# A change to a kernel

A Trainium2 kernel in Tile for eight cores. Each change is traced through the code before it is run; then its result is given, and at the end why.

## The inputs

From the reference program:

~~~python
kernel_name = 'mk_flamingo_gated_d1_seqx_r4_7ec5dc'
~~~

The reference program's inputs, by name, type and shape, before any split over the cores:

~~~text
x: bfloat16 [32, 112, 256]
ctx_512: bfloat16 [32, 375, 128]
g_xattn: bfloat16 [1]
g_ffn: bfloat16 [1]
L0_xattn_Wq: bfloat16 [256, 256]
L0_xattn_bq: bfloat16 [256]
L0_xattn_Wk: bfloat16 [128, 256]
L0_xattn_bk: bfloat16 [256]
L0_xattn_Wv: bfloat16 [128, 256]
L0_xattn_bv: bfloat16 [256]
L0_xattn_Wo: bfloat16 [256, 256]
L0_xattn_bo: bfloat16 [256]
L0_ffn_Wg: bfloat16 [256, 8]
L0_ffn_W1: bfloat16 [8, 256, 1024]
L0_ffn_b1: bfloat16 [8, 1024]
L0_ffn_W2: bfloat16 [8, 1024, 256]
L0_ffn_b2: bfloat16 [8, 256]
~~~

## The kernel

This version passes the check below.

~~~python
import numpy as np
import ml_dtypes
import concourse.bass as bass
from concourse import mybir
from concourse.libnrt import CoreAddress, get_dma_mask_from_physical, logical_to_physical_core_id
dt = mybir.dt
AF = mybir.ActivationFunctionType
ALU = mybir.AluOpType
AX = mybir.AxisListType
BF, F32 = dt.bfloat16, dt.float32
ALL = ("core_a", "core_b", "hbm")
NB, LQ, LK, DM, DI, NH, DK = 4, 112, 375, 256, 128, 16, 16
KC = 125
NTOK, CAP, FF = 3584, 896, 1024
ROUNDS = 4
BIG = 8192.0
def input_shard_spec():
    return {
        "x": (ALL, None, None),
        "ctx_512": (ALL, None, None),
        "L0_ffn_W1": (ALL, None, None),
        "L0_ffn_b1": (ALL, None),
        "L0_ffn_W2": (ALL, None, None),
        "L0_ffn_b2": (ALL, None),
    }
def _tables():
    p = np.arange(128)
    bf = np.zeros((128, 704), np.float32)
    bf[:, 0:128] = np.eye(128)
    bf[:, 128:256] = np.arange(128)[None, :]
    bf[:, 256:384] = 1.0
    bf[:, 384:512] = -1.0 * (p[:, None] >= p[None, :])
    bf[:, 512:528] = -0.5 * ((p[:, None] % 16) == np.arange(16)[None, :])
    bf[:, 528:556] = np.arange(28)[None, :]
    bf[:, 576:592] = (p[:, None] % 16) == np.arange(16)[None, :]
    f = np.zeros((128, 160), np.float32)
    f[:, 0:128] = np.eye(128)
    f[:, 128] = p
    f[:, 129:136] = p[:, None] + 128.0 * np.arange(7)[None, :] + BIG + 0.5
    for k in range(ROUNDS):
        w = 2.0 / 33.0 ** (k + 1)
        f[:, 136 + 2 * k : 138 + 2 * k] = w
        f[:, 144 + 2 * k] = (p % 16 + 1) * w
        f[:, 145 + 2 * k] = (p % 16 + 17) * w
    for m in range(4):
        bf[:, 608 + m] = (p // 16) % 4 == m
    return bf.astype(ml_dtypes.bfloat16), f
def kernel(tc, ins, outs):
    nc = tc.nc
    v, a, g, t, sp = nc.vector, nc.scalar, nc.gpsimd, nc.tensor, nc.sync
    tb_np, tf_np = _tables()
    tb_d = nc.inline_tensor(tb_np, name="tabb")
    tf_d = nc.inline_tensor(tf_np, name="tabf")
    Hall = nc.dram_tensor("h_all", [NTOK, DM], BF)
    Dd = nc.dram_tensor("d_own", [NTOK, DM], BF)
    Hv = Hall[:, :].rearrange("(b r p) f -> r p b f", b=NB, r=8)
    Dv = Dd[:, :].rearrange("(b s p) f -> s p b f", b=NB, s=8)
    RG = [list(range(8))]
    with tc.sbuf_pool(name="sb", bufs=1) as sb, tc.psum_pool(name="ps", bufs=1) as ps:
        def S(shape, dtype, name, bufs=1):
            return sb.tile(shape, dtype, name=name, tag=name, bufs=bufs)
        def W(shape, dtype, name):
            return ps.tile(shape, dtype, name=name, tag="w", bufs=3)
        def W2(shape, dtype, name):
            return ps.tile(shape, dtype, name=name, tag="po", bufs=1)
        x_sb = S([LQ, NB, DM], BF, "x_sb")
        ctx = S([KC, 12, DI], BF, "ctx")
        wk = S([128, DM], BF, "wk")
        wv = S([128, DM], BF, "wv")
        wq = S([128, 2, DM], BF, "wq")
        wo = S([128, 2, DM], BF, "wo")
        tb = S([128, 704], BF, "tb")
        tf = S([128, 160], F32, "tf")
        wg = S([128, 2, 8], BF, "wg")
        bqc = S([128, 2], BF, "bqc")
        bvc = S([128, 2], BF, "bvc")
        bor = S([1, DM], BF, "bor")
        gg = S([128, 2], BF, "gg")
        w1 = S([128, 2, FF], BF, "w1")
        w2 = S([128, 8, DM], BF, "w2")
        b1c = S([128, 8], BF, "b1c")
        b2b = S([128, DM], BF, "b2b")
        zt = S([128, 1792], BF, "zt")
        vpad = S([KC, 12, NH, 32], BF, "vpad")
        eps = S([LQ, 1], F32, "eps")
        half = S([LQ, 1], F32, "half")
        phalf = S([128, 1], F32, "phalf")
        ctx_v = ins["ctx_512"][:, :, :].rearrange("b (c p) d -> p (b c) d", p=KC)
        x_v = ins["x"][:, :, :].rearrange("b p d -> p b d")
        sp.dma_start(x_sb[:, 0:1, :], x_v[:, 0:1, :])
        a.dma_start(ctx[:, 0:3, :], ctx_v[:, 0:3, :])
        sp.dma_start(tb[:, 0:128], tb_d[:, 0:128])
        a.dma_start(tb[:, 608:612], tb_d[:, 608:612])
        a.dma_start(wk[:], ins["L0_xattn_Wk"][:, :])
        a.dma_start(ctx[:, 3:12, :], ctx_v[:, 3:12, :])
        sp.dma_start(wq[:], ins["L0_xattn_Wq"][:, :].rearrange("(c p) n -> p c n", p=128))
        g.dma_start(bqc[:], ins["L0_xattn_bq"][:].rearrange("(c p) -> p c", p=128))
        sp.dma_start(tf[:], tf_d[:, :])
        sp.dma_start(x_sb[:, 1:4, :], x_v[:, 1:4, :])
        sp.dma_start(wv[:], ins["L0_xattn_Wv"][:, :])
        sp.dma_start(bvc[:], ins["L0_xattn_bv"][:].rearrange("(c p) -> p c", p=128))
        sp.dma_start(wo[:], ins["L0_xattn_Wo"][:, :].rearrange("(c p) n -> p c n", p=128))
        sp.dma_start(bor[:], ins["L0_xattn_bo"][:].rearrange("(o n) -> o n", o=1))
        sp.dma_start(gg[:, 0:1], ins["g_xattn"][:].rearrange("(o n) -> o n", o=1).broadcast_to([128, 1]))
        sp.dma_start(gg[:, 1:2], ins["g_ffn"][:].rearrange("(o n) -> o n", o=1).broadcast_to([128, 1]))
        sp.dma_start(tb[:, 128:608], tb_d[:, 128:608])
        sp.dma_start(wg[:], ins["L0_ffn_Wg"][:, :].rearrange("(c p) n -> p c n", p=128))
        ident, iota128 = tb[:, 0:128], tb[:, 128:256]
        onesm, ntri = tb[:, 256:384], tb[:, 384:512]
        maska, iota28 = tb[:, 512:528], tb[:, 528:556]
        maskj = tb[:, 576:592]
        identf = tf[:, 0:128]
        fin = S([LQ, NB, 8, DM], BF, "fin")
        L = S([128, NB, LQ], F32, "L")
        Lr = S([128, NB * LQ], F32, "Lr")
        Rcv = S([LQ, NB, 8, DM], BF, "Rcv")
        wu = S([128, 512], BF, "wu")
        v.memset(wu[:], 0.5)
        cm = tc.collective(replica_groups=RG, shared_outs=[Hall[:, :], Lr[:], Rcv[:], fin[:]], sems=13)
        with cm as cc:
            s_h, s_l, s_d, s_f = cc.sems[0:4], cc.sems[4], cc.sems[5:9], cc.sems[9:13]
            xn = S([LQ, NB, DM], BF, "xn")
            xnT = S([128, 2, NB, LQ], BF, "xnT")
            qp = S([128, 2, 4, NB, LQ], BF, "qp")
            q0 = S([128, 2, NB, LQ], BF, "q0")
            bq2 = S([128, 2], F32, "bq2")
            bqm = S([128, 4], F32, "bqm")
            msk = S([128, 4], F32, "msk")
            ctxT = S([128, 12, KC], BF, "ctxT")
            kT = S([128, 2, 12, KC], BF, "kT")
            x1 = S([LQ, NB, DM], F32, "x1")
            hrow = S([LQ, NB, DM], BF, "hrow")
            hT = S([128, 2, NB, LQ], BF, "hT")
            rca = S([LQ, NB, NH], F32, "rca")
            rok = S([LQ, NB, NH], BF, "rok")
            rbad = S([1, NB * NH], BF, "rbad")
            flagf = S([1, 1], F32, "flagf")
            flag = S([1, 1], dt.int32, "flag")
            bo2 = S([1, DM], BF, "bo2")
            bo3 = S([LQ, DM], F32, "bo3")
            xb = S([LQ, NB, DM], F32, "xb")
            ones1 = onesm[0:1, 0:128]
            wgr = S([128, 2, 8, 16], BF, "wgr")
            tg = S([128, 2], F32, "tg")
            b12 = S([128, 8], F32, "b12")
            wgc = S([128, 2, 1], BF, "wgc")
            wgs = S([128, 1], BF, "wgs")
            rr = S([128, 1], F32, "rr")
            lo = S([128, 1], F32, "lo")
            tabk = S([128, 32, 32], BF, "tabk")
            stp = S([128, ROUNDS, 2], F32, "stp")
            jst = S([128, ROUNDS, 2], F32, "jst")
            def stats_v(src):
                st = S([LQ, 6], F32, "lnst", 4)
                mv = S([LQ, 2], F32, "lnmv", 4)
                v.bn_stats(st[:], src)
                v.bn_aggr(mv[:], st[:])
                return mv
            def stats_a(mv):
                rs = S([LQ, 1], F32, "lnrs", 4)
                a.activation(rs[:], mv[:, 1:2], AF.Ln, bias=eps[:])
                a.activation(rs[:], rs[:], AF.Exp, scale=-0.5)
                return mv, rs
            def stats_g(mv):
                rs = S([LQ, 1], F32, "lnrs", 4)
                g.tensor_scalar(rs[:], mv[:, 1:2], 1e-5, None, ALU.add)
                g.tensor_tensor(rs[:], rs[:], half[:], ALU.pow)
                return mv, rs
            def lnapply(eng, src, dst, mr):
                eng.tensor_scalar(dst, src, mr[0][:, 0:1], mr[1][:], ALU.subtract, ALU.mult)
            def x_tr(b):
                pt = W([128, 2, LQ], BF, "ptx")
                for c in range(2):
                    t.transpose(pt[:, c, :], xn[:, b, 128 * c : 128 * c + 128], ident[:LQ, :LQ])
                v.tensor_copy(xnT[:, :, b, :], pt[:])
            def q_mm(b0, b1, hh, eng):
                n = (b1 - b0) * LQ
                pq = W([128, n], F32, "pq")
                for c in range(2):
                    t.matmul(pq[:], wq[:, c, 128 * hh : 128 * hh + 128], xnT[:, c, b0:b1].rearrange("p b i -> p (b i)"), start=c == 0, stop=c == 1)
                dst = q0[:, hh, b0:b1].rearrange("p b i -> p (b i)")
                if eng is a:
                    a.activation(dst, pq[:], AF.Identity, bias=bq2[:, hh : hh + 1])
                else:
                    v.tensor_scalar(dst, pq[:], bq2[:, hh : hh + 1], None, ALU.add)
            def q_mask(b0, b1, hh, eng=g):
                n = b1 - b0
                eng.tensor_tensor(
                    qp[:, hh, :, b0:b1].rearrange("p m b i -> p m (b i)"),
                    q0[:, hh, b0:b1].rearrange("p b i -> p (b i)").unsqueeze(1).broadcast_to([128, 4, n * LQ]),
                    tb[:, 608:612].unsqueeze(2).broadcast_to([128, 4, n * LQ]),
                    ALU.mult,
                )
            def warm(k, n=256, late=False):
                wt = W([128, 512], F32, "wt") if late else ps.tile([128, 512], F32, name="wt", tag="st", bufs=2)
                for _ in range(k):
                    t.matmul(wt[:, 0:n], wu[:, 0:128], wu[:, 0:n], start=True, stop=True)
            def ctx_tr(b, eng):
                pt = W([128, 3, 128], BF, "ptc")
                for c in range(3):
                    t.transpose(pt[:, c, :KC], ctx[:, 3 * b + c, :], ident[:KC, :KC])
                if eng is a:
                    a.activation(ctxT[:, 3 * b : 3 * b + 3, :], pt[:, :, :KC], AF.Copy)
                else:
                    v.tensor_copy(ctxT[:, 3 * b : 3 * b + 3, :], pt[:, :, :KC])
            def k_proj(b, hh, eng):
                pk = W([128, 3 * KC], F32, "pk")
                t.matmul(pk[:], wk[:, 128 * hh : 128 * hh + 128], ctxT[:, 3 * b : 3 * b + 3, :].rearrange("p c k -> p (c k)"), start=True, stop=True)
                dst = kT[:, hh, 3 * b : 3 * b + 3, :].rearrange("p c k -> p (c k)")
                if eng is a:
                    a.activation(dst, pk[:], AF.Copy)
                else:
                    v.tensor_copy(dst, pk[:])
            pks = {}
            def k_mm(b, hh):
                pk = W([128, 3 * KC], F32, "pk")
                t.matmul(pk[:], wk[:, 128 * hh : 128 * hh + 128], ctxT[:, 3 * b : 3 * b + 3, :].rearrange("p c k -> p (c k)"), start=True, stop=True)
                pks[b, hh] = pk
            def k_ev(b, hh):
                a.activation(kT[:, hh, 3 * b : 3 * b + 3, :].rearrange("p c k -> p (c k)"), pks[b, hh][:], AF.Copy)
            def v_proj(b, c):
                pv = W([KC, DM], F32, "pv")
                t.matmul(pv[:], ctxT[:, 3 * b + c, :], wv[:], start=True, stop=True)
                v.tensor_copy(vpad[:, 3 * b + c, :, 0:DK], pv[:].rearrange("p (h d) -> p h d", h=NH))
            sts, pTs, pos_ = {}, {}, {}
            def scores(s):
                b, c, hh = s // 6, s % 6 // 2, s % 2
                st = ps.tile([KC, 2, 512], F32, name="st", tag="st", bufs=2)
                sts[s] = st
                for j in range(2):
                    r0 = 64 * j
                    t.matmul(
                        st[:, j, 0:448].rearrange("p (a i) -> p a i", a=4),
                        kT[r0 : r0 + 64, hh, 3 * b + c, :],
                        qp[r0 : r0 + 64, hh, :, b, :],
                        start=True,
                        stop=True,
                        tile_position=(r0, 0),
                    )
            def expo(s):
                pT = S([KC, 2, 448], BF, "pT", 4)
                pTs[s] = pT
                a.activation(pT[:], sts[s][:, :, 0:448], AF.Exp, scale=0.25)
            def pv_mm(s):
                b, c, hh = s // 6, s % 6 // 2, s % 2
                if s % 6 == 0:
                    pos_[b] = W2([128, 4, LQ], F32, "po")
                po = pos_[b]
                for jj in range(2):
                    G = 2 * hh + jj
                    for j in range(4):
                        t.matmul(
                            po[32 * j : 32 * j + 32, G, :],
                            vpad[:, 3 * b + c, 4 * G + j, :],
                            pTs[s][:, jj, 112 * j : 112 * j + 112],
                            start=s % 6 == 0 and jj == 0,
                            stop=s % 6 == 5 and jj == 1,
                            tile_position=(0, 32 * j),
                        )
            fs = {}
            def f_oT(b):
                oT = S([128, 4, LQ], BF, "oT", 2)
                if b == NB - 1:
                    a.activation(oT[:, 2:4], pos_[b][:, 2:4], AF.Copy)
                    v.tensor_copy(oT[:, 0:2], pos_[b][:, 0:2])
                else:
                    v.tensor_copy(oT[:], pos_[b][:])
                fs[b, "oT"] = oT
            def f_at(b):
                oT = fs[b, "oT"]
                pn = W([LQ, 4, 4, 32], BF, "pn")
                for G in range(4):
                    t.transpose(pn[:, G].rearrange("p j d -> p (j d)"), oT[:, G, :], ident)
                rc = rca[:, b, :]
                pn2 = pn[:].rearrange("p g j d -> p (g j) d")
                v.reciprocal(rc, pn2[:, :, DK])
                at = S([LQ, NH, DK], BF, "at", 2)
                v.tensor_tensor(at[:], pn2[:, :, 0:DK], rc.unsqueeze(2).broadcast_to([LQ, NH, DK]), ALU.mult)
                fs[b, "at"] = at[:]
                if b == NB - 1:
                    rcl = S([LQ, NB, NH], F32, "rcl")
                    v.tensor_scalar(rcl[:], rca[:], 1e-20, 1e20, ALU.max, ALU.min)
                    v.tensor_tensor(rok[:], rcl[:], rca[:], ALU.is_equal)
            def f_flag():
                pfl = W([128, NB * NH], F32, "pfl")
                t.matmul(pfl[:], onesm[:LQ, :], rok[:].rearrange("p b h -> p (b h)"), start=True, stop=True)
                v.tensor_scalar(rbad[:], pfl[0:1, :], LQ - 0.5, 0.0, ALU.is_lt, ALU.add, accum_out=flagf[:])
                v.tensor_copy(flag[:], flagf[:])
            def f_aT(b):
                at = fs[b, "at"]
                pa = W([128, 2, LQ], BF, "pa")
                for c in range(2):
                    t.transpose(pa[:, c, :], at.rearrange("p h d -> p (h d)")[:, 128 * c : 128 * c + 128], ident[:LQ, :LQ])
                aT = S([128, 2, LQ], BF, "aT", 2)
                v.tensor_copy(aT[:], pa[:])
                fs[b, "aT"] = aT
            def f_x1(b):
                aT = fs[b, "aT"]
                py = W([LQ, DM], F32, "py")
                for c in range(2):
                    t.matmul(py[:], aT[:, c, :], wo[:, c, :], start=c == 0, stop=c == 1)
                v.scalar_tensor_tensor(x1[:, b, :], py[:], tg[:LQ, 0:1], xb[:, b, :], ALU.mult, ALU.add)
            def f_st(b):
                mv = stats_v(x1[:, b, :])
                fs[b, "mr"] = (stats_a if b >= NB - 2 else stats_g)(mv)
            def f_ln(b):
                lnapply(v, x1[:, b, :], hrow[:, b, :], fs[b, "mr"])
            def f_hT(b):
                ph = W([128, 2, LQ], BF, "ph")
                for c in range(2):
                    t.transpose(ph[:, c, :], hrow[:, b, 128 * c : 128 * c + 128], ident[:LQ, :LQ])
                v.tensor_copy(hT[:, :, b, :], ph[:])
            def f_L(b):
                pl = W([128, LQ], F32, "pl")
                for c in range(2):
                    t.matmul(pl[:], wgr[:, c].rearrange("p e j -> p (e j)"), hT[:, c, b, :], start=c == 0, stop=c == 1)
                v.tensor_copy(L[:, b, :], pl[:])
            def tg1():
                v.tensor_scalar(tg[:], gg[:], 2.0, 60.0, ALU.mult, ALU.min)
            def tg2():
                a.activation(tg[:], tg[:], AF.Exp)
                v.tensor_scalar(tg[:], tg[:], 1.0, None, ALU.add)
                v.reciprocal(tg[:], tg[:])
                v.tensor_scalar(tg[:], tg[:], -2.0, 1.0, ALU.mult, ALU.add)
            def bo3f():
                pb = W([LQ, DM], F32, "pb3")
                for c in range(2):
                    t.matmul(pb[:], bvc[:, c : c + 1].broadcast_to([128, LQ]), wo[:, c, :], start=c == 0, stop=False)
                t.matmul(pb[:], ones1[:, :LQ], bor[:], start=False, stop=True)
                v.tensor_scalar(bo3[:], pb[:], tg[:LQ, 0:1], None, ALU.mult)
            def xbf(b):
                g.tensor_tensor(xb[:, b], x_sb[:, b, :], bo3[:], ALU.add)
            def tabf():
                g.tensor_copy(tabk[:], iota128[:, 0:32].unsqueeze(2).broadcast_to([128, 32, 32]))
            def misc2a():
                pid = g.partition_id()
                g.tensor_copy(wgc[:], wg[:, :, bass.ds(pid, 1)])
                wg2 = S([128, 2], F32, "wg2")
                g.tensor_tensor(wg2[:], wgc[:].rearrange("p c o -> p (c o)"), wgc[:].rearrange("p c o -> p (c o)"), ALU.mult)
                g.tensor_tensor(wgs[:], wg2[:, 0:1], wg2[:, 1:2], ALU.add)
            def misc2b():
                pw = W([128, 1], F32, "pw")
                t.matmul(pw[:], onesm, wgs[:], start=True, stop=True)
                v.tensor_scalar(rr[:], pw[:], 1e-20, 16.3 * 16.3, ALU.add, ALU.mult)
                g.tensor_tensor(rr[:], rr[:], phalf[:], ALU.pow)
                g.tensor_scalar(lo[:], rr[:], -1.0, None, ALU.mult)
                g.tensor_scalar(stp[:].rearrange("p k t -> p (k t)"), tf[:, 136:144], rr[:], None, ALU.mult)
                g.tensor_scalar(jst[:].rearrange("p k t -> p (k t)"), tf[:, 144:152], rr[:], None, ALU.mult)
            ET = mybir.EngineType
            with tc.manual_schedule(engines={ET.PE, ET.Activation, ET.DVE, ET.Pool}):
                g.memset(eps[:], 1e-5)
                g.memset(half[:], -0.5)
                g.memset(phalf[:], 0.5)
                g.memset(zt[:], 0.0)
                g.memset(vpad[:, 3:12, :, DK:32], 0.0)
                a.preload_act_table_set("natural_log_exp_and_others")
                v.memset(vpad[:, 0:3], 0.0)
                v.memset(vpad[:, 0:3, :, DK : DK + 1], 1.0)
                warm(7, 512)
                v.tensor_copy(bq2[:], bqc[:])
                g.tensor_copy(msk[:], tb[:, 608:612])
                g.tensor_tensor(bqm[:], bqc[:, 1:2].broadcast_to([128, 4]), tb[:, 608:612], ALU.mult)
                mrs = [stats_a(stats_v(x_sb[:, 0, :]))]
                ctx_tr(0, a)
                warm(1)
                lnapply(v, x_sb[:, 0, :], xn[:, 0, :], mrs[0])
                x_tr(0)
                k_proj(0, 0, a)
                warm(2)
                q_mm(0, 1, 0, v)
                pq = W([128, LQ], F32, "pq")
                for c in range(2):
                    t.matmul(pq[:], wq[:, c, 128:256], xnT[:, c, 0, :], start=c == 0, stop=c == 1)
                q_mask(0, 1, 0, v)
                k_proj(0, 1, v)
                warm(3)
                for m in range(4):
                    a.activation(qp[:, 1, m, 0], pq[:], AF.Identity, bias=bqm[:, m : m + 1], scale=msk[:, m : m + 1])
                mrs.append(stats_g(stats_v(x_sb[:, 1, :])))
                g.memset(vpad[:, 3:12, :, DK : DK + 1], 1.0)
                ctx_tr(1, v)
                warm(4)
                scores(0)
                v_proj(0, 0)
                lnapply(v, x_sb[:, 1, :], xn[:, 1, :], mrs[1])
                scores(1)
                F = [[] for _ in range(34)]
                def at_slot(slot, fn, *args):
                    F[slot].append(lambda: fn(*args))
                def st_x(b):
                    mrs.append(stats_g(stats_v(x_sb[:, b, :])))
                def ln_x(b):
                    lnapply(g, x_sb[:, b, :], xn[:, b, :], mrs[b])
                def wgrf():
                    g.tensor_copy(wgr[:], wg[:].unsqueeze(3).broadcast_to([128, 2, 8, 16]))
                def b12f():
                    g.tensor_copy(b12[:], b1c[:])
                plan = [
                    (0, st_x, 2), (0, x_tr, 1), (0, warm, 2, 256, True),
                    (1, v_proj, 0, 1), (1, warm, 2, 256, True), (1, st_x, 3), (1, tg1),
                    (2, q_mm, 1, 2, 0, v), (2, q_mm, 1, 2, 1, v), (2, q_mask, 1, 2, 1), (2, q_mask, 1, 2, 0, v),
                    (3, k_proj, 1, 0, v), (3, k_mm, 1, 1), (3, v_proj, 0, 2), (3, ln_x, 2), (3, tg2),
                    (4, k_ev, 1, 1), (4, ctx_tr, 2, v), (4, ln_x, 3),
                    (5, v_proj, 1, 0), (5, bo3f), (5, xbf, 0),
                    (6, f_oT, 0), (6, x_tr, 2),
                    (7, v_proj, 1, 1),
                    (8, f_at, 0), (8, q_mm, 2, 3, 0, v), (8, q_mm, 2, 3, 1, v), (8, q_mask, 2, 3, 0), (8, q_mask, 2, 3, 1),
                    (9, v_proj, 1, 2), (9, k_proj, 2, 0, v), (9, k_mm, 2, 1),
                    (10, k_ev, 2, 1), (10, f_aT, 0), (10, x_tr, 3), (10, ctx_tr, 3, v), (10, wgrf), (10, xbf, 1),
                    (11, f_x1, 0), (11, v_proj, 2, 0),
                    (12, f_oT, 1), (12, q_mm, 3, 4, 0, v), (12, q_mask, 3, 4, 0),
                    (13, v_proj, 2, 1), (13, f_st, 0), (13, xbf, 2),
                    (14, f_at, 1), (14, q_mm, 3, 4, 1, v), (14, q_mask, 3, 4, 1),
                    (15, v_proj, 2, 2), (15, k_proj, 3, 0, v), (15, k_mm, 3, 1), (15, misc2a),
                    (16, k_ev, 3, 1), (16, f_aT, 1), (16, f_ln, 0), (16, xbf, 3),
                    (17, f_x1, 1), (17, v_proj, 3, 0), (17, f_hT, 0), (17, tabf), (17, b12f),
                    (18, f_oT, 2), (18, f_L, 0),
                    (19, v_proj, 3, 1), (19, f_st, 1),
                    (20, f_at, 2), (20, misc2b),
                    (21, f_aT, 2), (21, v_proj, 3, 2), (21, f_ln, 1),
                    (22, f_x1, 2), (22, f_hT, 1),
                    (23, f_st, 2), (23, f_L, 1),
                    (24, warm, 3, 256, True), (24, f_oT, 3),
                    (25, f_at, 3), (25, warm, 5, 256, True), (25, f_ln, 2),
                    (27, f_aT, 3), (27, f_flag), (27, warm, 2, 256, True), (27, f_hT, 2),
                    (28, f_x1, 3), (28, f_st, 3), (28, f_L, 2), (28, warm, 12, 256, True),
                    (29, f_ln, 3), (30, f_hT, 3), (30, warm, 2, 256, True), (30, f_L, 3), (30, warm, 12, 256, True),
                ]
                for slot, fn, *args in plan:
                    at_slot(slot, fn, *args)
                for s in range(34):
                    if s < 24:
                        expo(s)
                    if s >= 1 and s + 1 < 24:
                        scores(s + 1)
                    if s % 2 == 0 and 2 <= s <= 24:
                        pv_mm(s - 2)
                        pv_mm(s - 1)
                    for f in F[s]:
                        f()
                    if s == 7:
                        for i in range(4):
                            sp.dma_start(Dd[896 * i : 896 * (i + 1), :].rearrange("(p r) f -> p (r f)", p=128), zt[:])
                        sp.dma_start(b1c[:], ins["L0_ffn_b1"][0, :].rearrange("(c p) -> p c", p=128))
                        sp.dma_start(w1[:], ins["L0_ffn_W1"][0, :, :].rearrange("(c p) n -> p c n", p=128))
                        sp.dma_start(w2[:], ins["L0_ffn_W2"][0, :, :].rearrange("(c p) n -> p c n", p=128))
                        sp.dma_start(b2b[:], ins["L0_ffn_b2"][:, :].broadcast_to([128, DM]))
            redo = nc.values_load(flag[:], min_val=0, max_val=NB * NH)
            with tc.If(redo > 0):
                ata = S([LQ, NB, NH, DK], BF, "ata")
                kTv = kT[:].rearrange("p h (b c) k -> p h b (c k)", c=3)
                qpv = qp[:].rearrange("p h m b i -> p (h m) b i")
                vpv = vpad[:].rearrange("p (b c) h d -> p b c h d", c=3)
                with tc.For_i(0, NB, 1) as ib:
                    qs = S([128, 8, LQ], BF, "qs")
                    ks = S([128, 2, 3 * KC], BF, "ks")
                    vs = S([KC, 3, NH, DK], BF, "vs")
                    v.tensor_copy(qs[:], qpv[:, :, bass.ds(ib, 1), :].rearrange("p s b i -> p s (b i)"))
                    v.tensor_copy(ks[:], kTv[:, :, bass.ds(ib, 1), :].rearrange("p h b k -> p h (b k)"))
                    for c in range(3):
                        v.tensor_copy(vs[:, c], vpv[:, bass.ds(ib, 1), c, :, 0:DK].rearrange("p b h d -> p (b h) d"))
                    for h in range(NH):
                        G, m = h // 4, h % 4
                        hh, r0 = G // 2, 64 * (G % 2)
                        sc = W([LQ, 3 * KC], F32, "sc")
                        t.matmul(sc[:], qs[r0 : r0 + 64, 4 * hh + m, :], ks[r0 : r0 + 64, hh, :], start=True, stop=True, tile_position=(r0, 0))
                        mx = S([LQ, 1], F32, "mx", 2)
                        v.tensor_reduce(mx[:], sc[:], AX.X, ALU.max)
                        v.tensor_scalar(mx[:], mx[:], -0.25, None, ALU.mult)
                        pr_ = S([LQ, 3 * KC], BF, "prow", 2)
                        dn = S([LQ, 1], F32, "dn", 2)
                        a.activation(pr_[:], sc[:], AF.Exp, bias=mx[:], scale=0.25, accum_out=dn[:])
                        pst = W([KC, 3, 128], BF, "pst")
                        for c in range(3):
                            t.transpose(pst[:, c, :LQ], pr_[:, KC * c : KC * c + KC], ident[:LQ, :LQ])
                        prt = S([KC, 3, LQ], BF, "prt", 2)
                        v.tensor_copy(prt[:], pst[:, :, :LQ])
                        pov = W2([LQ, DK], F32, "pov")
                        for c in range(3):
                            t.matmul(pov[:], prt[:, c, :], vs[:, c, h, :], start=c == 0, stop=c == 2)
                        v.reciprocal(dn[:], dn[:])
                        v.tensor_scalar(ata[:, bass.ds(ib, 1), h, :].rearrange("p b d -> p (b d)"), pov[:], dn[:], None, ALU.mult)
                for b in range(NB):
                    fs[b, "at"] = ata[:, b]
                    f_aT(b)
                    f_x1(b)
                    f_st(b)
                    f_ln(b)
                    f_hT(b)
                    f_L(b)
            il = cc.remote_dma_broadcast_einops(Lr[:], L[:].rearrange("p b i -> p (b i)"), remote_sem=s_l, rearrange="R (S p) f -> S (R p) f")
            i_h = [cc.remote_dma_broadcast_einops(Hv[:, :, b], hrow[:, b], remote_sem=s_h[b], repeat="R p f -> S R p f", exact_deps=True) for b in range(NB)]
            cc.wait_inc(s_l, il, acquire=[Lr[:]])
            for b in range(NB):
                cc.wait_inc(s_h[b], i_h[b], acquire=[Hall[:, :]])
            junk = S([128, 448], BF, "junk")
            junk2 = S([128, 448], BF, "junk2")
            j32 = S([128, 32], BF, "j32")
            LT = S([LQ, 32], F32, "LT")
            lp = nc.allow_low_precision("partial counts of at most 224 are exact in bf16")
            lp.__enter__()
            def wrm(k, n=512):
                wt = W([128, 512], F32, "wt")
                for _ in range(k):
                    t.matmul(wt[:, 0:n], wu[:, 0:128], wu[:, 0:n], start=True, stop=True)
            with tc.manual_schedule(engines={ET.PE, ET.Activation, ET.DVE, ET.Pool}):
                thr = S([128, 2], F32, "thr", 2)
                v.tensor_scalar(thr[:], jst[:, 0], lo[:], None, ALU.add)
                plt = W([LQ, NB, 128], F32, "plt")
                for b in range(NB):
                    t.transpose(plt[:, b, :], Lr[:, b * LQ : b * LQ + LQ], identf)
                wrm(5, 256)
                for k in range(ROUNDS):
                    cnt = S([128, 2], BF, "cnt", 2)
                    v.tensor_scalar(junk[:], Lr[:], thr[:, 0:1], -224.0, ALU.is_ge, ALU.add, accum_out=cnt[:, 0:1])
                    a.activation(junk2[:], Lr[:], AF.Sign, bias=thr[:, 1:2], scale=-1.0, accum_out=cnt[:, 1:2])
                    pc = W2([128, 32], F32, "pc")
                    t.matmul(pc[:, 16:32], cnt[:, 1:2].broadcast_to([128, 128]), maska, start=True, stop=True)
                    t.matmul(pc[:, 0:16], cnt[:, 0:1].broadcast_to([128, 128]), maskj, start=True, stop=True)
                    wrm(6, 256)
                    if k + 1 < ROUNDS:
                        base = S([128, 2], F32, "base", 2)
                        v.tensor_scalar(base[:], jst[:, k + 1], lo[:], None, ALU.add)
                    if k == 1:
                        v.tensor_copy(LT[:].rearrange("p (b r) -> p b r", b=NB), plt[:].rearrange("p b (r j) -> p b r j", r=8)[:, :, :, 0])
                    m = S([128, 1], F32, "m", 2)
                    v.tensor_scalar(j32[:], pc[:], -896.0, 0.0, ALU.is_ge, ALU.add, accum_out=m[:])
                    if k + 1 < ROUNDS:
                        thr = S([128, 2], F32, "thr", 2)
                        v.scalar_tensor_tensor(thr[:], stp[:, k], m[:], base[:], ALU.mult, ALU.add)
                    lo2 = S([128, 1], F32, "lo2", 2)
                    v.scalar_tensor_tensor(lo2[:], m[:], stp[:, k, 0:1], lo[:], ALU.mult, ALU.add)
                    lo = lo2
                mk = S([LQ, 32], BF, "mk")
                v.tensor_scalar(mk[:], LT[:], lo[:LQ], None, ALU.is_ge)
                px = W2([128, 2, 32], F32, "px")
                t.matmul(px[:, 0, :], onesm[:LQ, :], mk[:], start=True, stop=True)
                t.matmul(px[:LQ, 1, :], ntri[:LQ, :LQ], mk[:], start=True, stop=True)
                incl = S([128, 32], F32, "incl")
                v.tensor_tensor_scan(incl[:], onesm[:, 0:32], px[:, 0, :], BIG, ALU.mult, ALU.add)
                pos = S([LQ, 32], F32, "pos")
                v.tensor_tensor(pos[:], px[:LQ, 1, :], incl[:LQ], ALU.add)
                posi = S([LQ, 32], dt.int32, "posi")
                v.scalar_tensor_tensor(posi[:], mk[:], -BIG, pos[:], ALU.mult, ALU.add)
                loi = S([LQ, 32], dt.int32, "loi")
                hii = S([LQ, 32], dt.int32, "hii")
                v.tensor_scalar(hii[:], posi[:], 5, None, ALU.logical_shift_right)
                v.tensor_scalar(loi[:], posi[:], 31, None, ALU.bitwise_and)
                hib = S([LQ, 32], BF, "hib")
                lob = S([LQ, 32], BF, "lob")
                v.tensor_copy(hib[:], hii[:])
                v.tensor_copy(lob[:], loi[:])
                A = [S([LQ, 32, 16], BF, f"A{h}") for h in range(2)]
                Bh = [S([LQ, 28, 16], BF, f"Bh{h}") for h in range(2)]
                Bi = [S([LQ, 28, 16], BF, f"Bi{h}") for h in range(2)]
                pi = W2([128, 7], F32, "pi")
                wrm(6)
                for h in range(2):
                    n0, n1 = 16 * h, 16 * h + 16
                    v.tensor_tensor(Bh[h][:], hib[:, n0:n1].unsqueeze(1).broadcast_to([LQ, 28, 16]), tabk[:LQ, 0:28, n0:n1], ALU.is_equal)
                    a.activation(Bi[h][:].rearrange("p n k -> p (n k)"), Bh[h][:].rearrange("p n k -> p (n k)"), AF.Copy, scale=tf[:LQ, 128:129])
                    v.tensor_tensor(A[h][:], lob[:, n0:n1].unsqueeze(1).broadcast_to([LQ, 32, 16]), tabk[:LQ, :, n0:n1], ALU.is_equal)
                    for n in range(16):
                        for q in range(4):
                            t.matmul(
                                pi[32 * q : 32 * q + 32, :],
                                A[h][:, :, n],
                                Bi[h][:, :, n].rearrange("p (k q) -> p q k", q=4)[:, q, :],
                                start=n0 + n == 0,
                                stop=n0 + n == 31,
                                tile_position=(0, 32 * q),
                            )
                wrm(16, 256)
                cmp = S([128, 7, 32], BF, "cmp")
                v.tensor_tensor(cmp[:], tf[:, 129:136].unsqueeze(2).broadcast_to([128, 7, 32]), incl[:].unsqueeze(1).broadcast_to([128, 7, 32]), ALU.is_ge)
                cix = S([128, 7], F32, "cix")
                v.tensor_reduce(cix[:], cmp[:], AX.X, ALU.add)
                v.tensor_scalar(cix[:], cix[:], 112.0, None, ALU.mult)
                idx = S([128, 7], dt.uint32, "idx")
                v.tensor_tensor(idx[:], pi[:], cix[:], ALU.add)
                a.preload_act_table(AF.Gelu)
            lp.__exit__(None, None, None)
            yg = S([128, 7, DM], BF, "yg")
            for k in range(7):
                g.indirect_dma_start(yg[:, k, :], None, Hall[:, :], bass.IndirectOffsetOnAxis(ap=idx[:, k : k + 1], axis=0))
            xT = S([128, 2, CAP], BF, "xT")
            gt = S([128, 7], F32, "gt")
            b2g = S([128, 7, DM], F32, "b2g")
            groups = [(0, 1), (1, 3), (3, 5), (5, 7)]
            scat = []
            hids = {}
            def w1_prep(gi):
                k0, k1 = groups[gi]
                pt = W([128, 2, 2, 128], BF, "ptg")
                for k in range(k0, k1):
                    for c in range(2):
                        t.transpose(pt[:, c, k - k0, :], yg[:, k, 128 * c : 128 * c + 128], ident)
                v.tensor_copy(xT[:, :, 128 * k0 : 128 * k1].rearrange("p c (k n) -> p c k n", n=128), pt[:, :, 0 : k1 - k0, :])
                hids[gi] = S([128, 8, 256], BF, "hid", 2)
            def gate_mm(gi):
                k0, k1 = groups[gi]
                pg = W2([128, 4], F32, "pg")
                for k in range(k0, k1):
                    for c in range(2):
                        t.matmul(pg[:, k - k0 : k - k0 + 1], xT[:, c, 128 * k : 128 * k + 128], wgc[:, c, :], start=c == 0, stop=c == 1)
                v.tensor_copy(gt[:, k0:k1], pg[:, 0 : k1 - k0])
            def w1_block(gi, f2):
                k0, k1 = groups[gi]
                N = 128 * (k1 - k0)
                pf = ps.tile([128, 2, 512], F32, name="pf", tag="st", bufs=2)
                for ff in range(2):
                    f = 2 * f2 + ff
                    for c in range(2):
                        t.matmul(pf[:, ff, 0:N], w1[:, c, 128 * f : 128 * f + 128], xT[:, c, 128 * k0 : 128 * k1], start=c == 0, stop=c == 1)
                for ff in range(2):
                    f = 2 * f2 + ff
                    a.activation(hids[gi][:, f, 0:N], pf[:, ff, 0:N], AF.Gelu, bias=b12[:, f : f + 1])
            def gate(gi):
                k0, k1 = groups[gi]
                a.activation(gt[:, k0:k1], gt[:, k0:k1], AF.Tanh, scale=0.5)
                v.tensor_scalar(gt[:, k0:k1], gt[:, k0:k1], 0.5, 0.5, ALU.mult, ALU.add)
                v.tensor_scalar(gt[:, k0:k1], gt[:, k0:k1], tg[:, 1:2], None, ALU.mult)
                for k in range(k0, k1):
                    v.tensor_scalar(b2g[:, k, :], b2b[:], gt[:, k : k + 1], None, ALU.mult)
            pys = {}
            def w2_part(gi, k, f0, f1):
                k0, k1 = groups[gi]
                if f0 == 0:
                    pys[k] = W([128, DM], F32, "py2")
                py = pys[k]
                for f in range(f0, f1):
                    t.matmul(py[:], hids[gi][:, f, 128 * (k - k0) : 128 * (k - k0) + 128], w2[:, f, :], start=f == 0, stop=f == 7)
                if f1 == 8:
                    ys = S([128, DM], BF, "ys", 4)
                    v.scalar_tensor_tensor(ys[:], py[:], gt[:, k : k + 1], b2g[:, k, :], ALU.mult, ALU.add)
                    sc = g.indirect_dma_start(Dd[:, :], bass.IndirectOffsetOnAxis(ap=idx[:, k : k + 1], axis=0), ys[:], None)
                    for o in scat:
                        tc.declare_no_dep(sc.ins, o.ins, reason="scatter rows are disjoint")
                    scat.append(sc)
            with tc.manual_schedule(engines={ET.PE, ET.Activation, ET.DVE, ET.Pool}):
                w1_prep(0)
                wrm(4, 256)
                cuts = [[0, 0, 0, 0, 0], [0, 1, 2, 3, 4], [0, 2, 4, 6, 8], [0, 1, 3, 5, 8]]
                for gi in range(len(groups)):
                    parts = []
                    if gi:
                        for k in range(*groups[gi - 1]):
                            parts += [(gi - 1, k, 2 * q, 2 * q + 2) for q in range(4)]
                    for f2 in range(4):
                        w1_block(gi, f2)
                        if f2 == 0:
                            gate_mm(gi)
                        if f2 == 1:
                            gate(gi)
                        for pt_ in parts[cuts[gi][f2] : cuts[gi][f2 + 1]]:
                            w2_part(*pt_)
                        if gi == 0:
                            wrm(2, 256)
                        if f2 == (3 if gi == 0 else 2) and gi + 1 < len(groups):
                            w1_prep(gi + 1)
                for k in range(*groups[-1]):
                    for f in range(0, 8, 2):
                        w2_part(len(groups) - 1, k, f, f + 2)
                wrm(14)
            for b in range(NB):
                i3 = cc.remote_dma_broadcast_einops(Rcv[:, b], Dv[:, :, b], remote_sem=s_d[b], rearrange="R S p f -> S p R f")
                cc.wait_inc(s_d[b], i3, acquire=[Rcv[:, b]])
            res = S([LQ, NB, DM], BF, "res")
            for b in range(NB):
                pr = W([LQ, DM], F32, "pr")
                for r in range(8):
                    t.matmul(pr[:], ident[:LQ, :LQ], Rcv[:, b, r, :], start=r == 0, stop=r == 7)
                v.tensor_tensor(res[:, b, :], pr[:], x1[:, b, :], ALU.add)
            ov = outs[0][:, :, :].rearrange("(r b) p f -> p b r f", r=8)
            for arm in tc.SwitchCoreId([ET.Pool, ET.SP], n=256):
                rank = arm.logical % 8
                base = arm.logical - rank
                phys = [logical_to_physical_core_id(base + r, arm.node_id_4) for r in range(8)]
                to = CoreAddress.from_physical(phys[0])
                masks = [get_dma_mask_from_physical(q, phys[0]) for q in phys]
                for b in range(NB):
                    cc.remote_dma(fin[:, b, rank, :], res[:, b, :], remote_sem=s_f[b], pid=to.pnc, routing_id=to.rid, dma_engine_mask=masks[rank])
                if rank == 0:
                    for b in range(NB):
                        cc.wait_inc(s_f[b], sum(m.bit_count() for m in masks), acquire=[fin[:, b]])
                        sp.dma_start(ov[:, b], fin[:, b])
~~~

## The check

Each version is built for the chip and then run in the instruction-level simulator with its race detector on. The run must end, and the outputs must be finite and agree with the reference within bounds. A version can fail by a data race, a semaphore race, a deadlock, NaN or inf, wrong values, a read of memory that it has not written, or a refusal by the build. The simulator fills memory that was never written with NaN and refuses most reads of bytes that still belong to an earlier tile. Tile gives a tile its slot at its first write; tiles of one tag take their slots in the order in which the code first writes them, while other ready work may be reordered; a deadlock over slots is found when the kernel is built.

## Change 1, to the kernel above

~~~diff
--- before.py
+++ after.py
@@ -116,9 +116,9 @@
         Rcv = S([LQ, NB, 8, DM], BF, "Rcv")
         wu = S([128, 512], BF, "wu")
         v.memset(wu[:], 0.5)
-        cm = tc.collective(replica_groups=RG, shared_outs=[Hall[:, :], Lr[:], Rcv[:], fin[:]], sems=13)
+        cm = tc.collective(replica_groups=RG, shared_outs=[Hall[:, :], Lr[:], Rcv[:], fin[:]], sems=14)
         with cm as cc:
-            s_h, s_l, s_d, s_f = cc.sems[0:4], cc.sems[4], cc.sems[5:9], cc.sems[9:13]
+            s_h, s_l, s_d, s_f, s_x = cc.sems[0:4], cc.sems[4], cc.sems[5:9], cc.sems[9:13], cc.sems[13]
             xn = S([LQ, NB, DM], BF, "xn")
             xnT = S([128, 2, NB, LQ], BF, "xnT")
             qp = S([128, 2, 4, NB, LQ], BF, "qp")
@@ -294,11 +294,17 @@
                 aT = S([128, 2, LQ], BF, "aT", 2)
                 v.tensor_copy(aT[:], pa[:])
                 fs[b, "aT"] = aT
-            def f_x1(b):
+            def f_py(b, py=None):
                 aT = fs[b, "aT"]
-                py = W([LQ, DM], F32, "py")
+                py = W([LQ, DM], F32, "py") if py is None else py
                 for c in range(2):
                     t.matmul(py[:], aT[:, c, :], wo[:, c, :], start=c == 0, stop=c == 1)
+                fs[b, "py"] = py
+            def f_x1(b):
+                f_py(b)
+                f_x1e(b)
+            def f_x1e(b):
+                py = fs[b, "py"]
                 v.scalar_tensor_tensor(x1[:, b, :], py[:], tg[:LQ, 0:1], xb[:, b, :], ALU.mult, ALU.add)
             def f_st(b):
                 mv = stats_v(x1[:, b, :])
@@ -423,8 +429,7 @@
                     (24, warm, 3, 256, True), (24, f_oT, 3),
                     (25, f_at, 3), (25, warm, 5, 256, True), (25, f_ln, 2),
                     (27, f_aT, 3), (27, f_flag), (27, warm, 2, 256, True), (27, f_hT, 2),
-                    (28, f_x1, 3), (28, f_st, 3), (28, f_L, 2), (28, warm, 12, 256, True),
-                    (29, f_ln, 3), (30, f_hT, 3), (30, warm, 2, 256, True), (30, f_L, 3), (30, warm, 12, 256, True),
+                    (28, f_py, 3), (28, f_L, 2), (28, warm, 2, 256, True),
                 ]
                 for slot, fn, *args in plan:
                     at_slot(slot, fn, *args)
@@ -480,7 +485,11 @@
                             t.matmul(pov[:], prt[:, c, :], vs[:, c, h, :], start=c == 0, stop=c == 2)
                         v.reciprocal(dn[:], dn[:])
                         v.tensor_scalar(ata[:, bass.ds(ib, 1), h, :].rearrange("p b d -> p (b d)"), pov[:], dn[:], None, ALU.mult)
-                for b in range(NB):
+                py3 = fs[3, "py"]
+                fs[3, "at"] = ata[:, 3]
+                f_aT(3)
+                f_py(3, py3)
+                for b in range(3):
                     fs[b, "at"] = ata[:, b]
                     f_aT(b)
                     f_x1(b)
@@ -488,6 +497,15 @@
                     f_ln(b)
                     f_hT(b)
                     f_L(b)
+            with tc.manual_schedule(engines={ET.PE, ET.Activation, ET.DVE, ET.Pool}):
+                f_x1e(3)
+                f_st(3)
+                warm(10, 256, True)
+                f_ln(3)
+                f_hT(3)
+                warm(2, 256, True)
+                f_L(3)
+                warm(12, 256, True)
             il = cc.remote_dma_broadcast_einops(Lr[:], L[:].rearrange("p b i -> p (b i)"), remote_sem=s_l, rearrange="R (S p) f -> S (R p) f")
             i_h = [cc.remote_dma_broadcast_einops(Hv[:, :, b], hrow[:, b], remote_sem=s_h[b], repeat="R p f -> S R p f", exact_deps=True) for b in range(NB)]
             cc.wait_inc(s_l, il, acquire=[Lr[:]])
@@ -661,7 +679,7 @@
                 for k in range(*groups[-1]):
                     for f in range(0, 8, 2):
                         w2_part(len(groups) - 1, k, f, f + 2)
-                wrm(14)
+                wrm(20)
             for b in range(NB):
                 i3 = cc.remote_dma_broadcast_einops(Rcv[:, b], Dv[:, :, b], remote_sem=s_d[b], rearrange="R S p f -> S p R f")
                 cc.wait_inc(s_d[b], i3, acquire=[Rcv[:, b]])
@@ -679,7 +697,8 @@
                 to = CoreAddress.from_physical(phys[0])
                 masks = [get_dma_mask_from_physical(q, phys[0]) for q in phys]
                 for b in range(NB):
-                    cc.remote_dma(fin[:, b, rank, :], res[:, b, :], remote_sem=s_f[b], pid=to.pnc, routing_id=to.rid, dma_engine_mask=masks[rank])
+                    cc.remote_dma(fin[:, b, rank, :], res[:, b, :], remote_sem=s_f[b], pid=to.pnc, routing_id=to.rid, dma_engine_mask=masks[rank], local_sem=s_x)
+                cc.wait_inc(s_x, NB * masks[rank].bit_count(), acquire_for_writing=[res[:]], block_collective=True)
                 if rank == 0:
                     for b in range(NB):
                         cc.wait_inc(s_f[b], sum(m.bit_count() for m in masks), acquire=[fin[:, b]])
~~~

### Trace

1. The hunks in order.
   - `sems=14` and `s_x = cc.sems[13]`: one more collective semaphore.
   - `f_x1` is split into `f_py` (PE, tag "w", an optional given tile) and `f_x1e` (DVE, writes `x1[:, b]`).
   - Plan: slot 28 keeps `f_py(3)`, `f_L(2)` and a warm. The x1, statistics, norm, hT and L work of b = 3 leaves slots 28 to 30.
   - Redo block: `py3` is recomputed in place, and the tail loop covers b = 0..2.
   - A new manual block after the `If` does the tail of b = 3 with warms.
   - `wrm(14)` becomes `wrm(20)`.
   - The final sends gain `local_sem=s_x`, and each arm gains a wait on it.

2. Semaphore indices: `s_h` takes 0..3, `s_l` 4, `s_d` 5..8, `s_f` 9..12 and `s_x` 13. That makes 14 with no overlap, and index 13 is inside `sems=14`.

3. Does the split keep `f_x1` the same for b = 0..2? `f_py(b)` takes a new `W([LQ, DM], F32, "py")`, does two matmuls with start at c == 0 and stop at c == 1, and stores `fs[b, "py"]`. `f_x1e(b)` reads that entry. The DVE operation has one PSUM tensor input (`py`) with `xb` in SBUF, which is legal. The instructions are those of before.

4. Is everything of b = 3 written before it is read? `f_py(3)` at slot 28 reads `fs[3, "aT"]` from slot 27. `xb[:, 3]` comes from `xbf` at slot 16 and `tg` from `tg2` at slot 3. After the `If`, `f_x1e(3)` writes `x1[:, 3]`, `f_st(3)` reads it and sets `fs[3, "mr"]`, `f_ln(3)` writes `hrow[:, 3]`, `f_hT(3)` writes `hT[:, :, 3]`, and `f_L(3)` reads it and writes `L[:, 3]`. Only then do the sends of `L[:]` and `hrow[:, b]` come. Those bytes have no earlier reader, since the redo block now touches only b = 0..2 of `x1`, `hrow`, `hT` and `L`.

5. Which tile does `fs[3, "py"]` name after the `If`? The Python code of the `If` body is traced always. `py3 = fs[3, "py"]` is the slot-28 tile, `f_py(3, py3)` skips the allocation because `py is None` is false, and the entry is set to the same object. With the branch not taken, the bank holds the slot-28 product. With it taken, the first matmul has start=True: per the Trainium skill's PSUM page that clears the bits of the bank's written quadrants and overwrites, so the second adds to the new product only. Both paths leave 112 x 256 fp32 in the same bank.

6. `fs[3, "aT"]` is different: inside the `If` it becomes a tile born in the branch. Its readers afterwards would be unsafe on the untaken path. The new block calls `f_x1e`, `f_st`, `f_ln`, `f_hT` and `f_L`, none of which reads "aT" or "at". The "mr" entry of b = 3 is made in the new block itself.

7. Can the held `py3` starve tag "w", which has 3 slots? At slot 28 there are `py3`, `pl` (freed after its DVE copy) and `wt` (freed after its last matmul). Slot 28 is the last with entries, so two slots are free at the `If`.
   - Inside `For_i`, the first head uses `sc`, read by the reduce and the Exp, then `pst`, read by the copy to `prt`. Each head needs at most two at once, and the next `sc` can take the slot that the Exp has released. `pov` is in tag "po". Head 7 and head 15 are the same.
   - After the loop there are `pa` for b = 3, then `pa`, `py`, `ph`, `pl` for each of 0, 1, 2. Each is consumed by DVE before the next matmul that depends on it, so two slots suffice.

8. Would a strict rotation send the third tile to the slot of `py3`, whose release lies after the `If`? Tile allocates from a pool of free slots, not by a fixed cycle, so the two free ones serve. The printed code also shows a long hold: `plt` stays live past several `wrm` tiles of the same tag until the `LT` copy at k == 1. No cycle follows.

9. PSUM space: tag "w" has 3 banks (largest 2 KiB, `plt`), "st" has 2 x 2 banks and "po" one, 8 in all. `py` is 1 KiB per partition, so nothing grows.

10. The new manual block on its engines: PE does warm (10 matmuls of 256 columns into a fresh "w" tile), the transposes of `hrow`, warm, the two `f_L` matmuls, warm. DVE does x1, statistics, norm, the hT copy and the L copy. ACT does Ln and Exp of the statistics. PE's transposes need `hrow` from DVE, DVE's norm needs `rs` from ACT, ACT needs `mv` from DVE: a forward chain. By the first warm `py3` may still be held, which leaves two slots, and `wt` needs one. `ph` and `pl` follow; `py3` waits on nothing from PE after its matmuls. The cross-engine waits come from Tile's tracking of tiles such as `hrow`, `hT` and `py`.

11. Does the redo still cover what it did? `ata[:, 3]` is filled by the loop at ib = 3, then `f_aT(3)` and `f_py(3, py3)` use it. b = 0..2 run as before. The order 3, 0, 1, 2 matters only for tag "aT" (2 buffers): the tile for b = 3 is read by `f_py` at once and then frees. Statistics use `stats_a` for b >= 2, as before.

12. `wrm(20)` writes one tile 20 times with start=True, never reads it, and frees it at the last matmul. The `pr` tiles then follow.

13. The new wait: each arm issues four `remote_dma` calls with the mask of its own rank. The remote side expects `sum(m.bit_count() for m in masks)` per `s_f[b]`, i.e. one increment per engine per sender. By the same count the local side gets popcount per call and 4 x popcount in all, which equals `NB * masks[rank].bit_count()`. With popcount 2, for instance, that is 8.

14. Can a mix of increments meet that wait early? It asks for the full total of the four sends, so no partial mix reaches it. This heeds the warning of the Trainium skill's DMA page that in-flight DMAs sharing a semaphore make only partial counts ambiguous. `s_x` has no other user.

15. Can the wait hang? It depends on this core's own sends only, into `fin`, whose bytes nobody must free. On rank 0 it precedes the `s_f` waits, and the other seven cores send without waiting for rank 0. `res` is not rewritten afterwards, so `acquire_for_writing` orders nothing that could cycle. What `block_collective` does inside the builder is not printed, so nothing is rested on it.

16. Weighing: no fault was found on a printed line. The riskiest new access is the read of `py3` by `f_x1e(3)` after the `If`; it is closed by `py = W(...) if py is None else py`, with the slot held until that read and two others free. The remaining risk is the handling of a PSUM tile held over the branch and its loop, and of the new wait arguments. The forecast is a pass.

Verdict before the run: it passes the check (chance of passing: 80 in 100).

### Result

The version deadlocked.

~~~text
concourse.bass_interp.DeadlockException: Deadlock detected!
Tile sc_929 (needed by I-909, BassTileLoopBlock from kernel.py::459) is waiting for a slot of tag 'w' of pool 'ps' (bufs=3); only 1 of that tag's slots is held (by py_882), but this control-flow block can't start until as many are free as its body uses.
If the tiles on a line above must be live at the same time, raise bufs= for their tag or give some of them another tag.
Core 0 deadlocked waiting for tile slot sc_929 (space=PSUM, bytes=262144, tag=Some("w_ps_98")) in instruction I-909
Core 0, ins I-1250, InstMatmult from kernel.py::293 deadlocked waiting for instruction I-1048, InstTensorScalarPtr from kernel.py::487 to complete in instruction I-1250
Core 0, ins I-1250, InstMatmult from kernel.py::293 deadlocked waiting for instruction I-1188, InstTensorScalarPtr from kernel.py::487 to complete in instruction I-1250
~~~

## Trying a fix

The message says that the loop block which first needs `sc_929` cannot start: tag 'w' has bufs=3, `py_882` holds one slot, and the block wants as many free as its body uses. The body of `tc.For_i` writes `sc` and `pst` for 16 heads, 32 "w" tiles, so the whole tag is likely claimed, not the two that steps 7 and 8 count. `py_882` comes from `f_py(3)` at slot 28, and `f_x1e(3)` reads it only after the `If`, which cannot end before the loop. Moving that read behind the branch set it off. The two matmul lines wait on results of line 487, inside the stalled region. The repair can hold this product in a slot the branch never claims: "po" serves `pov`, while "st" is unused there and keeps the eight banks.

~~~diff
--- before.py
+++ after.py
@@ -297,5 +297,6 @@
             def f_py(b, py=None):
                 aT = fs[b, "aT"]
-                py = W([LQ, DM], F32, "py") if py is None else py
+                if py is None:
+                    py = ps.tile([LQ, DM], F32, name="py", tag="st", bufs=2) if b == NB - 1 else W([LQ, DM], F32, "py")
                 for c in range(2):
                     t.matmul(py[:], aT[:, c, :], wo[:, c, :], start=c == 0, stop=c == 1)
~~~

With `py` of b = 3 in tag "st", all three "w" slots can be free at the loop, since `pl` and the warm tiles end before it. The score tiles are released by slot 23, and `pf` comes after `f_x1e(3)`. Its 1 KiB fits the 4 KiB slot, so PSUM stays at eight banks. What remains is a PSUM tile rewritten inside the branch, and the untested `local_sem` and its blocking wait, which this deadlock could have hidden. Chance of passing: 82 in 100.

The patched version passed the check.

The run confirms that holding `py` of b = 3 in tag "st" removes the deadlock; the patched version was not run on a chip. The patch cures the fault and keeps the change. It gives up one "st" slot from slot 28 to `f_x1e(3)`, where the printed code first writes no other "st" tile. The version also passes with `local_sem` and its wait, but no run tested those lines alone.

## Why change 1 failed

The rule that decides the case comes from the message: a control-flow block waits until as many slots of a tag are free as its body uses. The tile held in tag "w" could be released only by `f_x1e(3)`, which follows the `If` that contains the loop, so the count could never be met. That the body's use comes to all three slots follows from two free ones being too few.

Before the change `f_x1(3)` wrote and read `py` at slot 28, so no "w" tile was live across the branch.

On a chip. The build stops while the instructions are being ordered, so no program exists and nothing reaches a chip.

The trace in hindsight. Step 7 asked the right question and closed it wrongly. It said "Each head needs at most two at once, and the next `sc` can take the slot that the Exp has released", treating the loop body as straight-line code that takes slots as it goes.

Step 8 then dismissed the hold because "Tile allocates from a pool of free slots" and pointed to `plt`. That tile stays live past `wrm` tiles but crosses no `tc.If` or `tc.For_i`, so it is no precedent. Two free slots do not serve a loop block that needs three, and "No cycle follows" is false: the loop waits for the slot of `py3`, and the read that releases it comes after the loop.

Step 16 rests on the same reading with "two others free", though it did name this place as a remaining risk. Step 10 counts slots in the straight-line block after the `If`, which is not the block that could not start. The waits on `s_x` in steps 13 to 15 are unchanged in the patched version, which passed.

To carry over. When a change makes a tile live across an `If` or `For_i`, compare the slots left in its tag with what the block's body uses, since the block needs them free before it starts; a count of tiles live at one time inside the body is not enough.
